# A change to a kernel

A Trainium2 kernel in raw Bass. Each change is traced through the code before it is run; then its result is given, and at the end why.

## The inputs

From the reference program:

~~~python
kernel_name = 'mk_macaron_d1_jaxref_r8_33ab12'
_drawn_inputs = setup_inputs
def setup_inputs(seed: int=0):
    np.random.seed(seed)
    _w = jnp.asarray
    def _L0_attn_setup():
        import jax, jax.numpy as jnp
        import numpy as np
        B, N, D = (4, 512, 128)
        EPS = 1e-05
        key = jax.random.key(seed)
        kx, kq, kk, kv, ka, kg, ko = jax.random.split(key, 7)
        s = D ** (-0.5)
        return {'x': jax.random.normal(kx, (B, N, D), dtype=jnp.float32), 'gamma': jnp.ones((D,), dtype=jnp.float32), 'wq': jax.random.normal(kq, (D, D), dtype=jnp.float32) * s, 'wk': jax.random.normal(kk, (D, D), dtype=jnp.float32) * s, 'wv': jax.random.normal(kv, (D, D), dtype=jnp.float32) * s, 'wa': jax.random.normal(ka, (D, 2 * D), dtype=jnp.float32) * s, 'wg': jax.random.normal(kg, (D, D), dtype=jnp.float32) * s, 'wo': jax.random.normal(ko, (D, D), dtype=jnp.float32) * s}
    _L0_attn_in = _L0_attn_setup()
    def _L0_ffn_setup():
        import jax, jax.numpy as jnp
        import numpy as np
        BLOCK = 16
        _GRID = jnp.array([0.0, 0.5, 1.0, 1.5, 2.0, 3.0, 4.0, 6.0], dtype=jnp.float32)
        _MID = jnp.array([0.25, 0.75, 1.25, 1.75, 2.5, 3.5, 5.0], dtype=jnp.float32)
        def fp4_quant_dequant(x):
            shape = x.shape
            xb = x.reshape(shape[:-1] + (shape[-1] // BLOCK, BLOCK))
            scale = jnp.max(jnp.abs(xb), axis=-1, keepdims=True) / 6.0
            scale = jnp.maximum(scale, jnp.float32(1e-12))
            xn = xb / scale
            idx = jnp.searchsorted(_MID, jnp.abs(xn))
            q = _GRID[idx] * jnp.sign(xn) * scale
            return q.reshape(shape)
        def fp4_linear(x, w):
            xq = fp4_quant_dequant(x)
            wq = fp4_quant_dequant(w)
            return jnp.einsum('bsk,nk->bsn', xq, wq)
        key = jax.random.key(seed)
        k1, k2, k3, k4 = jax.random.split(key, 4)
        H, I = (128, 352)
        x = jax.random.normal(k1, (4, 512, H), dtype=jnp.float32)
        w_gate = jax.random.normal(k2, (I, H), dtype=jnp.float32) * 0.02
        w_up = jax.random.normal(k3, (I, H), dtype=jnp.float32) * 0.02
        w_down = jax.random.normal(k4, (H, I), dtype=jnp.float32) * 0.02
        return {'x': x, 'w_gate': w_gate, 'w_up': w_up, 'w_down': w_down}
    _L0_ffn_in = _L0_ffn_setup()
    _d = {'L0_attn_x': _L0_attn_in['x'], 'L0_attn_gamma': _L0_attn_in['gamma'], 'L0_attn_wq': _L0_attn_in['wq'], 'L0_attn_wk': _L0_attn_in['wk'], 'L0_attn_wv': _L0_attn_in['wv'], 'L0_attn_wa': _L0_attn_in['wa'], 'L0_attn_wg': _L0_attn_in['wg'], 'L0_attn_wo': _L0_attn_in['wo'], 'L0_ffn_w_gate': _L0_ffn_in['w_gate'], 'L0_ffn_w_up': _L0_ffn_in['w_up'], 'L0_ffn_w_down': _L0_ffn_in['w_down']}
    _x0 = _d['L0_attn_x']
    _d['L0_attn_x'] = jax.random.normal(jax.random.fold_in(jax.random.key(seed), 1), (8, 256, 128), dtype=_x0.dtype)
    del _x0
    return _d
def setup_inputs(seed=0):
    import zlib
    import numpy as np
    out = dict(_drawn_inputs(seed))
    spreads = {'L0_attn_gamma': (1.0, 0.2)}
    factors = {'L0_ffn_w_gate': 4.936, 'L0_ffn_w_up': 4.626, 'L0_ffn_w_down': 4.722}
    for name, (base, spread) in spreads.items():
        noise = np.random.default_rng([zlib.crc32(name.encode()), seed]).standard_normal(out[name].shape)
        drawn = base * np.exp(spread * noise) if base else spread * noise
        out[name] = jnp.asarray(drawn.astype(out[name].dtype))
    for name, factor in factors.items():
        out[name] = (out[name] * factor).astype(out[name].dtype)
    return out
~~~

## The kernel

This version passes the check below. Parts that the changes do not touch are left out, as marked.

~~~python
from contextlib import ExitStack
import concourse.bass as bass
import numpy as np
from concourse import mybir
ALU = mybir.AluOpType
ACT = mybir.ActivationFunctionType
AX = mybir.AxisListType
F32 = mybir.dt.float32
BF16 = mybir.dt.bfloat16
I32 = mybir.dt.int32
P = 128
BANK = 512
BLOCK = 16
# ... lines 14 to 26 left out
def macaron(nc, x, gamma, wq, wk, wv, wa, wg, wo, w_gate, w_up, w_down, out):
    B, N, D = x.shape
    I = w_gate.shape[0]
    assert D == P and N == 2 * P
    TILES = B * N // P
    PAIRS = TILES // 2
    PD = 2 * D
    PI = 2 * I
    QC = PD + PI
    QB = QC // BLOCK
    CH = [(c, min(P, I - c)) for c in range(0, I, P)]
    NCH = len(CH)
# ... lines 39 to 43 left out
    CHUNK = BANK
    CHUNKS = B * N // CHUNK
# ... lines 46 to 52 left out
    with ExitStack() as ctx:
        def sb(name, shape, dt=F32):
            return ctx.enter_context(nc.sbuf_tensor(name, shape, dt))
        def sem(name):
            return ctx.enter_context(nc.semaphore(name))
        psum = ctx.enter_context(nc.psum_tensor("psum", [P, 8, BANK], F32))
        x_tok = sb("x_tok", [P, TILES, D])
        ident = sb("ident", [P, P])
# ... lines 61 to 65 left out
        w_amax = sb("w_amax", [P, W_COLS // BLOCK])
        w_nscale = sb("w_nscale", [P, W_COLS // BLOCK])
        w_inv = sb("w_inv", [P, W_COLS // BLOCK])
        w_sq = sb("w_sq", [P, W_COLS], BF16)
        w_round = sb("w_round", [P, W_COLS])
        gate_T = sb("gate_T", [P, I])
        up_T = sb("up_T", [P, I])
        down_T = sb("down_T", [P, NCH, D])
        gamma_col = sb("gamma_col", [P, 1])
        gamma_s = sb("gamma_s", [P, 1])
        proj_raw = sb("proj_raw", [P, 6, D])
        proj_w = sb("proj_w", [P, 6, D])
        wo_sb = sb("wo_sb", [P, D])
# ... lines 79 to 87 left out
        q_nscale = sb("q_nscale", [P, 3, QB])
        q_inv = sb("q_inv", [P, 2, QB])
        q_val = sb("q_val", [P, 2, QC])
        q_round = sb("q_round", [P, 2, QC])
        q_fp4 = sb("q_fp4", [P, 2, QC])
        pre_T = sb("pre_T", [P, AHEAD, PD])
        xh_T = sb("xh_T", [P, 2, 2, NCH + 1, P])
        silu = sb("silu", [P, 2, 2, I])
        L = B * N
        a_T = sb("a_T", [P, AHEAD, PD])
# ... lines 98 to 115 left out
        GATE, UP, TT, SQ, DN = 0, 1, 3, 5, 7
        up_ps = psum[:, UP:UP + 2, 0:I]
        down_ps = psum[:, DN, 0:PD].rearrange("p (t d) -> p t d", d=D)
        sq_ps = psum[:, SQ:SQ + 2, :].rearrange("p b n -> p (b n)").bitcast(I32)
        A_RI, A_QK, A_VG = (0, 5), (1, 6), (2, 3)
        A_XT = 4
        W_RI, W_QK, W_VG = (0, 1), (2, 3), (4, 5)
        LOW, HIGH = (4, 1, 0, 3), (5, 6, 2, 7)
        OUT = HIGH
# ... lines 125 to 157 left out
        q_scaled = sem("q_scaled")
        q_inverse = sem("q_inverse")
        q_valued = sem("q_valued")
        q_squared = sem("q_squared")
        q_added = sem("q_added")
        q_rounded = sem("q_rounded")
        q_fp4ed = sem("q_fp4ed")
        q_turned = sem("q_turned")
        q_T_ready = sem("q_T_ready")
        gate_done = sem("gate_done")
        up_done = sem("up_done")
# ... lines 169 to 174 stand in the diff
        last_rounded = sem("last_rounded")
        last_fp4ed = sem("last_fp4ed")
        last_turned = sem("last_turned")
        last_T_ready = sem("last_T_ready")
        last_down = sem("last_down")
        last_out = sem("last_out")
        ffn_added = sem("ffn_added")
        a_normed = sem("a_normed")
# ... lines 183 to 218 left out
        attn_added = sem("attn_added")
        def pair_of(f, j):
            return f * PAIRS + j
# ... lines 222 to 225 left out
        def round_of_x(f, j):
            if j >= AHEAD:
                return round_of(f, j - AHEAD)
            return batch(f, [first <= j < first + n for first, n in BATCHES[f]].index(True))
        def cols_of(s):
            return (0 if s + AHEAD < PAIRS else PD), QC
        def q_slot(f, s):
            return (len(BATCHES[f]) + s) % 2
# ... lines 234 to 239 stand in the diff
            return slice(PD + t * I, PD + (t + 1) * I)
        def batch_bank(f, b):
            return TT + (b % 2 if f == 0 else 1)
        def norm_count(f, j):
            return 2 * (j // 2 + 1) + f * 2 * (CHUNKS + PAIRS)
        def blocks(ap):
            return ap.rearrange("p (b k) -> p b k", k=BLOCK)
        def spread(ap, n):
            return ap.unsqueeze(2).to_broadcast([P, n, BLOCK])
        block = ctx.enter_context(nc.Block())
        @block.sync
        def _(sp):
            for n in range(LOADS):
                sp.dma_start(x_tok[:, n * TL:(n + 1) * TL, :], x_v[:, n * TL:(n + 1) * TL, :]).then_inc(x_in[n], 16)
                if n == 0:
                    sp.dma_start(w_raw[:, NCH * D:(2 * NCH - 1) * D].rearrange("p (c k) -> p c k", k=D),
                                 w_up[0:(NCH - 1) * P, :].rearrange("(c p) k -> p c k", p=P)).then_inc(w_in, 16)
                    sp.dma_start(w_raw[0:REST, (2 * NCH - 1) * D:2 * NCH * D], w_up[(NCH - 1) * P:I, :]).then_inc(w_in, 16)
# ... lines 258 to 260 left out
            for n, w in enumerate((wq, wk, wv, wg)):
# ... lines 262 to 264 left out
            for i in range(LAST):
                sp.wait_ge(ffn_added, pair_of(1, i) + 1)
                sp.dma_start(out_v[:, 2 * i:2 * i + 2, :], x_tok[:, 2 * i:2 * i + 2, :]).then_inc(out_done, 16)
            sp.wait_ge(last_out, 1)
            sp.dma_start(out_v[:, 2 * LAST, :], x_tok[:, 2 * LAST, :]).then_inc(out_done, 16)
            sp.wait_ge(out_done, 16 * (PAIRS + 1))
        @block.tensor
        def _(pe):
            def turn_batch(f, b):
                q, (first, n) = batch(f, b), BATCHES[f][b]
                pe.wait_ge(q_fp4ed, q + 1)
                wait(pe, q_T_ready, q)
                if f > 0:
                    pe.wait_ge(y_ready, 1)
                for k in range(2 * n):
                    mm = nc.tensor.transpose(psum[:, batch_bank(f, b), k * P:(k + 1) * P], q_fp4[:, b % 2, k * D:(k + 1) * D],
                                             ident[:, :])
                mm.then_inc(q_turned, 1)
            def turn(f, s):
                q, slot = round_of(f, s), q_slot(f, s)
                carried = s + AHEAD - PAIRS
                pe.wait_ge(q_fp4ed, q + 1)
                pe.wait_ge(q_T_ready, q)
                if f == 0 and carried >= 0:
                    pe.wait_ge(a_normed, 2 * carried + 2)
                    wait(pe, a_T_ready, carried)
                if f > 0 and s == 0:
                    pe.wait_ge(y_ready, 4)
                for t in range(2):
                    if f == 0 or carried < 0:
                        nc.tensor.transpose(psum[:, TT + t, NCH * P:(NCH + 1) * P], q_fp4[:, slot, t * D:(t + 1) * D], ident[:, :])
                    for c, (at, n) in enumerate(CH):
                        mm = nc.tensor.transpose(psum[0:n, TT + t, c * P:(c + 1) * P],
                                                 q_fp4[:, slot, PD + t * I + at:PD + t * I + at + n], ident[:, :])
                mm.then_inc(q_turned, 1)
            def x_T(j, t):
                if j < AHEAD:
                    return pre_T[:, j, t * P:(t + 1) * P]
                return xh_T[:, j % 2, t, NCH, :]
            def gate_mm(f, j, t):
                if t == 0:
                    pe.wait_ge(q_T_ready, round_of_x(f, j) + 1)
                    if f > 0 and j == 0:
                        pe.wait_ge(y_ready, 3)
                wait(pe, silu_ready, 2 * pair_of(f, j) + t)
                nc.tensor.matmul(psum[:, GATE, 0:I], x_T(j, t), gate_T[:, :], start=True, stop=True).then_inc(gate_done, 1)
            def up_mm(f, j):
                wait(pe, hid_ready, pair_of(f, j))
                if f > 0 and j == 0:
                    pe.wait_ge(y_ready, 2)
                    pe.wait_ge(attn_added, 3)
                for t in range(2):
                    mm = nc.tensor.matmul(psum[:, UP + t, 0:I], x_T(j, t), up_T[:, :], start=True, stop=True)
                mm.then_inc(up_done, 1)
            def down_mm(f, s):
                pe.wait_ge(q_T_ready, round_of(f, s) + 1)
                wait(pe, ffn_added, pair_of(f, s))
                if f > 0 and s == 0:
                    pe.wait_ge(attn_added, 4)
                for t in range(2):
                    for c, (at, n) in enumerate(CH):
                        mm = nc.tensor.matmul(psum[:, DN, t * D:(t + 1) * D], xh_T[0:n, s % 2, t, c, :], down_T[0:n, c, :],
                                              start=(c == 0), stop=(c == NCH - 1))
                mm.then_inc(down_ready, 1)
            def turn_down_weights():
                pe.wait_ge(w_fp4ed, 3)
                for c, (at, n) in enumerate(CH):
                    mm = nc.tensor.transpose(psum[0:n, DN, c * P:(c + 1) * P],
                                             w_raw[:, GU_COLS + at:GU_COLS + at + n], ident[:, :])
                mm.then_inc(w_turned, 1)
            def turn_a(i):
                pe.wait_ge(a_normed, 2 * i + 2)
                wait(pe, a_T_ready, i)
                for t in range(2):
                    at = (2 * i + t) * D
                    mm = nc.tensor.transpose(psum[:, A_XT, t * P:(t + 1) * P], a_norm[:, at:at + D], ident[:, :])
                mm.then_inc(a_turned, 1)
            def project_part(bank, i, weights):
                for half, w in enumerate(weights):
                    mm = nc.tensor.matmul(psum[:, bank[i % 2], half * N:(half + 1) * N], proj_w[:, w, :],
                                          a_T[:, i % AHEAD, :], start=True, stop=True)
                return mm
            def project_ri(i):
                pe.wait_ge(a_T_ready, i + 1)
                if i == 0:
                    pe.wait_ge(proj_ready, 1)
                    pe.wait_ge(silu_ready, 2 * PAIRS)
                if i == 1:
                    pe.wait_ge(q_rounded, FIRST_ROUND[1])
# ... lines 354 to 361 left out
            def project_vg(i):
                if i == 1:
                    pe.wait_ge(q_T_ready, FIRST_ROUND[1])
# ... lines 365 to 368 left out
            def project_x(c):
                pe.wait_ge(scanned, 2 * c + 2)
                nc.tensor.matmul(psum[:, OUT[c], :], ident[:, :],
                                 x_tok[:, c * CHUNK_TILES:(c + 1) * CHUNK_TILES, :].rearrange("p t d -> p (t d)"),
                                 start=True, stop=False, skip_group_check=True)
            def project_out(c):
                pe.wait_ge(y_ready, c + 1)
                for t in range(CHUNK_TILES):
                    at = c * CHUNK + t * P
                    mm = nc.tensor.matmul(psum[:, OUT[c], t * D:(t + 1) * D], y_out[:, at:at + P], wo_sb[:, :],
                                          start=False, stop=True, skip_group_check=True)
                mm.then_inc(attn_out, 1)
            def ffn_step(f, s):
                if s + 3 < PAIRS:
                    up_mm(f, s + 3)
                turn(f, s)
                if s + 3 < PAIRS:
                    gate_mm(f, s + 3, 1)
                down_mm(f, s)
                if s + 4 < PAIRS:
                    gate_mm(f, s + 4, 0)
            def turn_weights(m):
                for c, (at, n) in enumerate(CH):
                    mm = nc.tensor.transpose(psum[:, (GATE, UP)[m], at:at + n],
                                             w_raw[0:n, (m * NCH + c) * D:(m * NCH + c + 1) * D], ident[0:n, 0:n])
                mm.then_inc(w_turned, 1)
            pe.wait_ge(ident_ready, 1)
            pe.wait_ge(w_inverse, 1)
            for n in range(36):
                nc.tensor.transpose(psum[:, DN, 0:P], ident[:, :], ident[:, :])
# ... lines 399 to 409 left out
            up_mm(0, 0)
            gate_mm(0, 1, 0)
            gate_mm(0, 1, 1)
            up_mm(0, 1)
# ... lines 414 to 416 left out
            up_mm(0, 2)
# ... lines 418 to 420 left out
            for n in range(12):
                nc.tensor.transpose(psum[:, DN, 0:P], ident[:, :], ident[:, :])
# ... lines 423 to 427 left out
            turn(0, PAIRS - 2)
            project_ri(1)
            project_qk(1)
            turn(0, PAIRS - 1)
            project_ri(2)
            down_mm(0, PAIRS - 2)
# ... lines 434 to 437 left out
            down_mm(0, PAIRS - 1)
# ... lines 439 to 448 left out
            pe.wait_ge(gate_copied, PAIRS)
            pe.wait_ge(qk_copied, PAIRS)
            for c in range(CHUNKS - 1):
                project_x(c)
                project_out(c)
            turn_batch(1, 0)
            gate_mm(1, 0, 0)
            up_mm(1, 0)
# ... lines 457 to 470 stand in the diff
                pe.wait_ge(last_fp4ed, t + 1)
                pe.wait_ge(q_rounded, LAST_ROUND)
                for c, (at, n) in enumerate(CH):
# ... lines 474 to 485 stand in the diff
                    mm = nc.tensor.matmul(psum[:, LAST_DN[t], 0:D], xh_T[0:n, LAST % 2, t, c, :], down_T[0:n, c, :],
                                          start=(c == 0), stop=(c == NCH - 1))
                mm.then_inc(last_down, 1)
        @block.scalar
        def _(act):
            def square_weights(n, a, b):
                act.wait_ge(w_valued, n)
                nc.scalar.activation(w_sq[:, a:b], w_raw[:, a:b], ACT.Square, scale=SQUARE_SCALE).then_inc(w_squared, 1)
            def turned_weights(m):
                act.wait_ge(w_turned, m + 1)
                nc.scalar.copy((gate_T, up_T)[m][:, :], psum[:, (GATE, UP)[m], 0:I]).then_inc(w_ready, 1)
            def down_weights():
                act.wait_ge(w_turned, 3)
                nc.scalar.copy(down_T[:, 0:NCH - 1, :], psum[:, DN, 0:(NCH - 1) * P].rearrange("p (c n) -> p c n", n=D)
                               ).then_inc(w_ready, 1)
                nc.scalar.copy(down_T[0:REST, NCH - 1, :], psum[0:REST, DN, (NCH - 1) * P:NCH * P]).then_inc(w_ready, 1)
            def norm_x(f, j, slot, at):
                act.wait_ge(norm_ready, norm_count(f, j))
                for t in range(2):
                    tile = 2 * j + t
                    nc.scalar.activation(q_in[:, slot, at + t * D:at + (t + 1) * D], x_tok[:, tile, :], ACT.Identity,
                                         scale=norm_scale[:, tile:tile + 1], bias=norm_shift[:, tile:tile + 1]
                                         ).then_inc(x_normed, 1)
            def square_batch(f, b):
                q, n = batch(f, b), BATCHES[f][b][1] * PD
                act.wait_ge(q_valued, q + 1)
                wait(act, q_rounded, q - 1)
                if f > 0:
                    act.wait_ge(attn_added, b + 1)
                nc.scalar.activation(sq_ps[:, b % 2 * CHUNK:b % 2 * CHUNK + n], q_val[:, b % 2, 0:n], ACT.Square,
                                     scale=FOURTH_SCALE).then_inc(q_squared, 1)
            def square(f, s):
                q, (lo, hi) = round_of(f, s), cols_of(s)
                act.wait_ge(q_valued, q + 1)
                act.wait_ge(q_rounded, q)
                nc.scalar.activation(sq_ps[:, lo:hi], q_val[:, q_slot(f, s), lo:hi], ACT.Square,
                                     scale=FOURTH_SCALE).then_inc(q_squared, 1)
            def copy_batch(f, b):
                first, n = BATCHES[f][b]
                act.wait_ge(q_turned, batch(f, b) + 1)
                nc.scalar.copy(pre_T[:, first:first + n, :].rearrange("p j n -> p (j n)"), psum[:, batch_bank(f, b), 0:n * PD]
                               ).then_inc(q_T_ready, 1)
            def copy(f, s):
                act.wait_ge(q_turned, round_of(f, s) + 1)
                n = NCH + 1 if s + AHEAD < PAIRS else NCH
                nc.scalar.copy(xh_T[:, s % 2, :, 0:n, :].rearrange("p t c k -> p t (c k)"), psum[:, TT:TT + 2, 0:n * P]
                               ).then_inc(q_T_ready, 1)
            def silu_gate(f, j, t):
                act.wait_ge(gate_done, 2 * pair_of(f, j) + t + 1)
                wait(act, hid_ready, pair_of(f, j) - 1)
                nc.scalar.activation(silu[:, j % 2, t, :], psum[:, GATE, 0:I], ACT.Silu).then_inc(silu_ready, 1)
            def norm_a(i):
                act.wait_ge(norm_ready, 2 * (CHUNKS + i + 1))
                slot = q_slot(0, PAIRS - AHEAD + i)
                for t in range(2):
                    tile = 2 * i + t
                    out = q_fp4[:, slot, t * D:(t + 1) * D] if i < AHEAD else a_norm[:, tile * D:(tile + 1) * D]
                    nc.scalar.activation(out, x_tok[:, tile, :], ACT.Identity, scale=norm_scale[:, tile:tile + 1],
                                         bias=norm_shift[:, tile:tile + 1]).then_inc(a_normed, 1)
            def copy_a(i):
                if i < AHEAD:
                    act.wait_ge(q_turned, round_of(0, PAIRS - AHEAD + i) + 1)
                    turned = psum[:, TT:TT + 2, NCH * P:(NCH + 1) * P]
                else:
                    act.wait_ge(a_turned, i - AHEAD + 1)
                    wait(act, vg_done, i - AHEAD + 1)
                    turned = psum[:, A_XT, 0:PD].rearrange("p (t k) -> p t k", t=2)
                nc.scalar.copy(a_T[:, i % AHEAD, :].rearrange("p (t k) -> p t k", t=2), turned).then_inc(a_T_ready, 1)
# ... lines 554 to 559 left out
            def take_qk(i):
                act.wait_ge(qk_done, i + 1)
                nc.scalar.copy(qk[:, :, i * N:(i + 1) * N], psum[:, A_QK[i % 2], :].rearrange("p (h n) -> p h n", h=2)
                               ).then_inc(qk_copied, 1)
            def take_gate(i):
                act.wait_ge(vg_done, i + 1)
                nc.scalar.copy(gate[:, i * N:(i + 1) * N], psum[:, A_VG[i % 2], N:2 * N]).then_inc(gate_copied, 1)
            def magnitude(i):
                at = slice(i * N, (i + 1) * N)
# ... lines 569 to 571 left out
            def norm_later(f, s):
                if s + AHEAD < PAIRS:
                    norm_x(f, s + AHEAD, q_slot(f, s), 0)
            def ffn_step(f, s):
                copy(f, s)
                if f == 0 and s + AHEAD >= PAIRS:
                    copy_a(s + AHEAD - PAIRS)
                if s + 3 < PAIRS:
                    silu_gate(f, s + 3, 1)
                if s + 4 < PAIRS:
                    silu_gate(f, s + 4, 0)
                if f == 0 and 0 <= s + AHEAD + 1 - PAIRS < AHEAD:
                    norm_a(s + AHEAD + 1 - PAIRS)
                if s + 2 < PAIRS:
                    square(f, s + 2)
            act.dma_start(w_raw[:, 0:(NCH - 1) * D].rearrange("p (c k) -> p c k", k=D),
                          w_gate[0:(NCH - 1) * P, :].rearrange("(c p) k -> p c k", p=P)).then_inc(w_in, 16)
            act.dma_start(w_raw[0:REST, (NCH - 1) * D:NCH * D], w_gate[(NCH - 1) * P:I, :]).then_inc(w_in, 16)
# ... lines 590 to 618 left out
            silu_gate(0, 2, 1)
            norm_later(0, 2)
            silu_gate(0, 3, 0)
            square(0, 1)
# ... lines 623 to 629 left out
            copy(0, PAIRS - 2)
# ... lines 631 to 635 left out
            copy(0, PAIRS - 1)
# ... lines 637 to 664 left out
            def turn_fraction(c):
                at = slice(c * CHUNK, (c + 1) * CHUNK)
# ... lines 667 to 675 left out
                if c == 3:
                    act.wait_ge(kv_ready, PAIRS)
                    act.wait_ge(ffn_added, PAIRS)
# ... lines 679 to 684 left out
            def waves(c):
                at = slice(c * CHUNK, (c + 1) * CHUNK)
# ... lines 687 to 692 left out
            def silu_late(c):
                at = slice(c * CHUNK, (c + 1) * CHUNK)
# ... lines 695 to 713 left out
            def x_back(c):
                act.wait_ge(attn_out, c + 1)
                nc.scalar.copy(x_tok[:, c * CHUNK_TILES:(c + 1) * CHUNK_TILES, :].rearrange("p t d -> p (t d)"),
                               psum[:, OUT[c], :]).then_inc(attn_added, 1)
            x_back(0)
            norm_x(1, 0, 0, 0)
            norm_x(1, 1, 0, PD)
            x_back(1)
            square_batch(1, 0)
            norm_x(1, 2, 1, 0)
            norm_x(1, 3, 1, PD)
            x_back(2)
            copy_batch(1, 0)
            square_batch(1, 1)
# ... lines 728 to 741 stand in the diff
            norm_later(1, 3)
            for s in range(LAST - 2):
                ffn_step(1, s)
            copy(1, LAST - 2)
            act.wait_ge(hid_ready, 2 * PAIRS)
            for t in range(2):
# ... lines 748 to 754 stand in the diff
                nc.scalar.copy(xh_T[:, LAST % 2, t, 0:NCH, :].rearrange("p c k -> p (c k)"), psum[:, SQ + t, 0:NCH * P]
                               ).then_inc(last_T_ready, 1)
            act.wait_ge(last_out, 2)
            act.dma_start(out_v[:, 2 * LAST + 1, :], x_tok[:, 2 * LAST + 1, :]).then_inc(out_done, 16)
        @block.gpsimd
        def _(pool):
            def layer_norm_scale(f, c):
                n = CHUNK_TILES
                at = slice(c * n, (c + 1) * n)
                turned = f * CHUNKS + c + 1
# ... lines 765 to 767 left out
                nc.gpsimd.tensor_scalar(norm_shift[:, at], mean_var[:, at, 0], -1.0, None, ALU.mult).then_inc(mean_turned, 1)
# ... lines 769 to 772 left out
                nc.gpsimd.tensor_tensor(norm_shift[:, at], norm_shift[:, at], norm_scale[:, at], ALU.mult
                                        ).then_inc(norm_ready, 1)
            def value(q, slot, lo, hi):
                n = (hi - lo) // BLOCK
                pool.wait_ge(q_inverse, q + 1)
                nc.gpsimd.tensor_tensor(blocks(q_val[:, slot, lo:hi]), blocks(q_in[:, slot, lo:hi]),
                                        spread(q_inv[:, slot, lo // BLOCK:hi // BLOCK], n), ALU.mult).then_inc(q_valued, 1)
            def fp4(q, slot, lo, hi):
                n = (hi - lo) // BLOCK
                pool.wait_ge(q_rounded, q + 1)
                pool.wait_ge(q_scaled, 2 * q + 2)
                wait(pool, q_turned, q - 1)
                nc.gpsimd.tensor_tensor(blocks(q_fp4[:, slot, lo:hi]), blocks(q_round[:, slot, lo:hi]),
                                        spread(q_nscale[:, q % 3, lo // BLOCK:hi // BLOCK], n), ALU.mult).then_inc(q_fp4ed, 1)
            def w_value(n, a, b):
                pool.wait_ge(w_inverse, n)
                nc.gpsimd.tensor_tensor(blocks(w_raw[:, a:b]), blocks(w_raw[:, a:b]),
                                        spread(w_inv[:, a // BLOCK:b // BLOCK], (b - a) // BLOCK), ALU.mult
                                        ).then_inc(w_valued, 1)
            def down_fp4():
# ... lines 793 to 795 left out
                nc.gpsimd.tensor_tensor(blocks(w_raw[:, a:b]), blocks(w_round[:, a:b]),
                                        spread(w_nscale[:, a // BLOCK:b // BLOCK], (b - a) // BLOCK), ALU.mult
                                        ).then_inc(w_fp4ed, 1)
            def attn_norm_scale(i):
                at = slice(2 * i, 2 * i + 2)
                pool.wait_ge(pair_varied, 2 * i + 2)
                nc.gpsimd.tensor_scalar(pair_sq[:, i, :], pair_mean_var[:, i, :, 1], D + EPS, EPS * EPS,
                                        ALU.mult, ALU.add).then_inc(norm_squared, 1)
                nc.gpsimd.tensor_scalar(norm_shift[:, at], pair_mean_var[:, i, :, 0], -1.0, None, ALU.mult
                                        ).then_inc(mean_turned, 1)
                pool.wait_ge(norm_squared, CHUNKS + i + 1)
                nc.gpsimd.tensor_tensor(norm_scale[:, at], pair_sq[:, i, :], minus_half[:, 0:2], ALU.pow
                                        ).then_inc(norm_ready, 1)
                pool.wait_ge(mean_turned, CHUNKS + i + 1)
                pool.wait_ge(norm_ready, 2 * (CHUNKS + i) + 1)
                nc.gpsimd.tensor_tensor(norm_shift[:, at], norm_shift[:, at], norm_scale[:, at], ALU.mult
                                        ).then_inc(norm_ready, 1)
            def value_batch(f, b):
                value(batch(f, b), b % 2, 0, BATCHES[f][b][1] * PD)
            def fp4_batch(f, b):
                fp4(batch(f, b), b % 2, 0, BATCHES[f][b][1] * PD)
            def ffn_step(f, d):
                if d < PAIRS:
                    value(round_of(f, d), q_slot(f, d), *cols_of(d))
                if f == 0 and d in (5, 6):
                    attn_norm_scale(d - 4)
                if 1 <= d <= PAIRS:
                    fp4(round_of(f, d - 1), q_slot(f, d - 1), *cols_of(d - 1))
# ... lines 824 to 828 left out
            nc.gpsimd.memset(ident[:, :], 0.0).then_inc(ident_zero, 1)
# ... lines 830 to 833 left out
            nc.gpsimd.affine_select(out=ident[:, :], in_=ident[:, :], compare_op=ALU.not_equal, fill=1.0,
# ... lines 835 to 842 left out
            nc.gpsimd.tensor_scalar(gamma_s[:, :], gamma_col[:, :], float(np.float32(np.sqrt(D))), None, ALU.mult
# ... lines 844 to 855 left out
            def gated(c):
                at = slice(c * CHUNK, (c + 1) * CHUNK)
                pool.wait_ge(qk_copied, 2 * c + 2)
                pool.wait_ge(gate_ready, c + 1)
                nc.gpsimd.tensor_tensor(q_gate[:, at], q_gate[:, at], gate[:, at], ALU.mult).then_inc(q_gate_ready, 1)
# ... lines 861 to 864 left out
            def denominator(i):
                at = slice(i * N, (i + 1) * N)
                pool.wait_ge(radius_ready, i + 1)
                nc.gpsimd.tensor_tensor(denom[:, at], radii[:, 0, at], radius[:, at], ALU.add).then_inc(denom_ready, 1)
            def half_tangent(i):
                at = slice(i * N, (i + 1) * N)
                pool.wait_ge(inverse_ready, i + 1)
                pool.wait_ge(y_half_ready, i + 1)
                nc.gpsimd.tensor_tensor(tangent[:, at], y_half[:, at], denom[:, at], ALU.mult).then_inc(tangent_ready, 1)
            def half_turns(c, odd):
                at = slice(c * CHUNK, (c + 1) * CHUNK)
# ... lines 876 to 879 left out
                nc.gpsimd.tensor_scalar(by_two, below, float(sign * np.pi / 2), float(-sign * np.pi / 4), ALU.mult, ALU.add
# ... lines 881 to 906 left out
                half_turns(c, 0)
                half_turns(c, 1)
            def sine_kv(c):
                at = slice(c * CHUNK, (c + 1) * CHUNK)
                pool.wait_ge(sin_ready, c + 1)
                nc.gpsimd.tensor_tensor(y_half[:, at], kv[:, at], sine[:, at], ALU.mult).then_inc(kv_sined, 1)
            def sine_back(c):
                at = slice(c * CHUNK, (c + 1) * CHUNK)
                pool.wait_ge(scanned, 2 * c + 1)
# ... lines 916 to 923 stand in the diff
            sine_back(1)
            layer_norm_scale(1, 0)
            gated(2)
            sine_back(2)
            value_batch(1, 0)
            layer_norm_scale(1, 1)
            gated(3)
            fp4_batch(1, 0)
            value_batch(1, 1)
            layer_norm_scale(1, 2)
            sine_back(3)
# ... lines 935 to 937 left out
            value(round_of(1, 1), q_slot(1, 1), *cols_of(1))
            fp4(round_of(1, 0), q_slot(1, 0), *cols_of(0))
            for d in range(2, LAST):
                ffn_step(1, d)
            pool.wait_ge(q_inverse, LAST_ROUND + 1)
            n = I // BLOCK
            for t in range(2):
                at = last_cols(t)
# ... lines 946 to 959 stand in the diff
            nc.vector.memset(w_raw[REST:P, (NCH - 1) * D:NCH * D], 0.0).then_inc(w_pad, 1)
            nc.vector.memset(w_raw[REST:P, (2 * NCH - 1) * D:2 * NCH * D], 0.0).then_inc(w_pad, 1)
            def chunk_stats(f, c):
                done = f * CHUNKS + c
                wait(dve, varied, done * CHUNK_TILES)
                for t in range(CHUNK_TILES):
                    nc.vector.bn_stats(stats[:, t, :], x_tok[:, c * CHUNK_TILES + t, :]).then_inc(stated, 1)
                for t in range(CHUNK_TILES):
                    dve.wait_ge(stated, done * CHUNK_TILES + t + 1)
                    nc.vector.bn_aggr(mean_var[:, c * CHUNK_TILES + t, :], stats[:, t, :]).then_inc(varied, 1)
            def block_amax(amax, src):
                return nc.vector.tensor_reduce(amax, blocks(src), AX.X, ALU.max, apply_absolute_value=True)
# ... lines 972 to 975 left out
            def scales(q, slot, lo, hi):
                a, b = lo // BLOCK, hi // BLOCK
                if lo < PD:
# ... lines 979 to 981 left out
                nc.vector.tensor_scalar(q_inv[:, slot, a:b], q_amax[:, slot, a:b], 4 * SIXTH * TIE_DOWN,
                                        4 * SCALE_MIN * TIE_DOWN, ALU.mult, ALU.max).then_inc(q_scaled, 1)
                wait(dve, q_fp4ed, q - 2)
                nc.vector.tensor_scalar(q_nscale[:, q % 3, a:b], q_amax[:, slot, a:b], -4 * SIXTH, -4 * SCALE_MIN,
                                        ALU.mult, ALU.min).then_inc(q_scaled, 1)
                dve.wait_ge(q_scaled, 2 * q + 1)
                nc.vector.reciprocal(q_inv[:, slot, a:b], q_inv[:, slot, a:b]).then_inc(q_inverse, 1)
            scales.x_tiles = {}
            for f in range(2):
                for b, (first, n) in enumerate(BATCHES[f]):
                    scales.x_tiles[batch(f, b)] = 2 * pair_of(f, first + n)
                for s in range(PAIRS - AHEAD):
                    scales.x_tiles[round_of(f, s)] = 2 * pair_of(f, s + AHEAD + 1)
            def rounding(q, slot, lo, hi, sq):
                dve.wait_ge(q_squared, q + 1)
                wait(dve, q_fp4ed, q - 1)
                round_add(q_round[:, slot, lo:hi], sq, q_val[:, slot, lo:hi], MAGIC / 4).then_inc(q_added, 1)
                dve.wait_ge(q_added, q + 1)
                round_subtract(q_round[:, slot, lo:hi], sq, MAGIC / 4).then_inc(q_rounded, 1)
            def batch_scales(f, b):
                scales(batch(f, b), b % 2, 0, BATCHES[f][b][1] * PD)
            def batch_rounding(f, b):
                n = BATCHES[f][b][1] * PD
                rounding(batch(f, b), b % 2, 0, n, sq_ps[:, b % 2 * CHUNK:b % 2 * CHUNK + n])
            def hidden(f, j):
                dve.wait_ge(silu_ready, 2 * pair_of(f, j) + 2)
                dve.wait_ge(up_done, pair_of(f, j) + 1)
                nc.vector.tensor_tensor(q_in[:, q_slot(f, j), PD:QC].rearrange("p (t n) -> p t n", t=2), silu[:, j % 2, :, :], up_ps,
                                        ALU.mult).then_inc(hid_ready, 1)
            def leave(f, j):
                at = x_tok[:, 2 * j:2 * j + 2, :]
                dve.wait_ge(down_ready, pair_of(f, j) + 1)
                nc.vector.scalar_tensor_tensor(out=at, in0=down_ps, scalar=0.5, in1=at, op0=ALU.mult, op1=ALU.add
                                               ).then_inc(ffn_added, 1)
            def attn_stats(i):
                dve.wait_ge(ffn_added, i + 1)
# ... lines 1018 to 1022 left out
            def after_hidden(f, d):
                if d < PAIRS:
                    dve.wait_ge(hid_ready, pair_of(f, d) + 1)
                    scales(round_of(f, d), q_slot(f, d), *cols_of(d))
                if d >= 3:
                    leave(f, d - 3)
                if 1 <= d <= PAIRS:
                    lo, hi = cols_of(d - 1)
                    rounding(round_of(f, d - 1), q_slot(f, d - 1), lo, hi, sq_ps[:, lo:hi])
# ... lines 1032 to 1037 left out
            def weights(n, a, b):
                ba, bb = a // BLOCK, b // BLOCK
                w, amax, nscale, inv = w_raw[:, a:b], w_amax[:, ba:bb], w_nscale[:, ba:bb], w_inv[:, ba:bb]
                def w_amax_scale():
                    block_amax(amax, w).then_inc(w_amaxed, 1)
                    dve.wait_ge(w_amaxed, n)
                    nc.vector.tensor_scalar(nscale, amax, -SIXTH, -SCALE_MIN, ALU.mult, ALU.min).then_inc(w_scaled, 1)
                    nc.vector.tensor_scalar(inv, amax, SIXTH * TIE_DOWN, SCALE_MIN * TIE_DOWN, ALU.mult, ALU.max
# ... lines 1046 to 1055 left out
            def gate_up_fp4(m):
                a, b = m * NCH * D, (m + 1) * NCH * D
                dve.wait_ge(w_rounded, 1)
                nc.vector.tensor_tensor(blocks(w_raw[:, a:b]), blocks(w_round[:, a:b]),
                                        spread(w_nscale[:, a // BLOCK:b // BLOCK], (b - a) // BLOCK), ALU.mult
                                        ).then_inc(w_fp4ed, 1)
            def side_imag(i):
                at, slot = slice(i * N, (i + 1) * N), i % 2
# ... lines 1064 to 1067 left out
                nc.vector.tensor_tensor(y_half[:, at], side[:, at], psum[:, A_RI[slot], N:2 * N], ALU.mult
                                        ).then_inc(y_half_ready, 1)
            def keys_values(i):
                at, slot = slice(i * N, (i + 1) * N), i % 2
                dve.wait_ge(qk_copied, i + 1)
                dve.wait_ge(gate_copied, i + 1)
                nc.vector.tensor_tensor(kv[:, at], qk[:, 1, at], psum[:, A_VG[slot], 0:N], ALU.mult
                                        ).then_inc(kv_ready, 1)
            def inverse(i):
                at = slice(i * N, (i + 1) * N)
# ... lines 1078 to 1126 left out
            def angle(c):
                at = slice(c * CHUNK, (c + 1) * CHUNK)
# ... lines 1129 to 1135 left out
            def fraction(c):
                at = slice(c * CHUNK, (c + 1) * CHUNK)
                dve.wait_ge(whole_ready, c + 1)
                dve.wait_ge(angle_ready, c + 1)
                nc.vector.scalar_tensor_tensor(out=turns[:, at], in0=psum[:, LOW[c], :].bitcast(I32), scalar=float(-np.pi),
                                               in1=tangent[:, at], op0=ALU.mult, op1=ALU.add).then_inc(frac_ready, 1)
# ... lines 1142 to 1152 left out
            def cosine_kv(c):
                at = slice(c * CHUNK, (c + 1) * CHUNK)
                dve.wait_ge(cos_ready, c + 1)
                nc.vector.tensor_tensor(denom[:, at], kv[:, at], psum[:, LOW[c], :], ALU.mult).then_inc(kv_cosined, 1)
            def scans(c):
                at = slice(c * CHUNK, (c + 1) * CHUNK)
                dve.wait_ge(coef_cut, c + 1)
                dve.wait_ge(kv_sined, c + 1)
                nc.vector.tensor_tensor_scan(tangent[:, at], psum[:, HIGH[c], :], y_half[:, at], 0.0, ALU.mult, ALU.add
                                             ).then_inc(scanned, 1)
                dve.wait_ge(kv_cosined, c + 1)
                nc.vector.tensor_tensor_scan(recip[:, at], psum[:, HIGH[c], :], denom[:, at], 0.0, ALU.mult, ALU.add
                                             ).then_inc(scanned, 1)
            def recombine(c):
                at = slice(c * CHUNK, (c + 1) * CHUNK)
                low = psum[:, LOW[c], :]
# ... lines 1169 to 1174 stand in the diff
                nc.vector.tensor_tensor(low, low, y_half[:, at], ALU.add).then_inc(y_sum, 1)
                dve.wait_ge(y_sum, c + 1)
                nc.vector.tensor_tensor(y_out[:, at], low, q_gate[:, at], ALU.mult).then_inc(y_ready, 1)
            def add_attn(c):
                dve.wait_ge(attn_added, c + 1)
                chunk_stats(1, c)
            cosine_kv(0)
# ... lines 1182 to 1188 stand in the diff
            cosine_kv(2)
            scans(2)
            batch_scales(1, 0)
            add_attn(1)
            recombine(2)
            batch_rounding(1, 0)
            batch_scales(1, 1)
            add_attn(2)
            cosine_kv(3)
            scans(3)
            batch_rounding(1, 1)
            recombine(3)
            ffn_step(1, 0)
# ... lines 1202 to 1207 stand in the diff
                at = last_cols(t)
                dve.wait_ge(last_squared, t + 1)
# ... lines 1210 to 1215 stand in the diff
                dve.wait_ge(last_down, t + 1)
                nc.vector.scalar_tensor_tensor(out=at, in0=psum[:, LAST_DN[t], 0:D], scalar=0.5, in1=at, op0=ALU.mult, op1=ALU.add
                                               ).then_inc(last_out, 1)
_INS = ["L0_attn_x", "L0_attn_gamma", "L0_attn_wq", "L0_attn_wk", "L0_attn_wv", "L0_attn_wa", "L0_attn_wg", "L0_attn_wo",
        "L0_ffn_w_gate", "L0_ffn_w_up", "L0_ffn_w_down"]
_OUTS = [((8, 256, 128), "float32")]
def kernel(**inputs):
    import numpy as _np
# ... lines 1224 to 1232 left out
    for i, (shape, dtype) in enumerate(_OUTS):
# ... lines 1234 to 1238 left out
~~~

## The check

Each version is built for the chip and then run in the instruction-level simulator with its race detector on. The run must end, and the outputs must be finite and agree with the reference within bounds. A version can fail by a data race, a semaphore race, a deadlock, NaN or inf, wrong values, a read of memory that it has not written, or a refusal by the build. The simulator fills memory that was never written with NaN and refuses most reads of bytes that still belong to an earlier tile. The race detector takes semaphore waits and drains, with what follows from them, as order. Queue order serves between TensorE's matmuls and transposes, except in the row-tile case below; on another engine it does not order a compute instruction's write after an earlier compute instruction's read, whatever the distance. It also counts as data races, when nothing orders them, two engines on one PSUM bank and 32-partition quadrant, reads included; two matmuls from different row tiles of one tiling mode into one bank and quadrant; and two Pool instructions in which different Q7 cores both read or both write the same 16 partitions, the cores being counted from each operand's start partition. A wait on an engine's compute instruction covers its earlier compute instructions. Most reads of SBUF or PSUM bytes last written under another tensor's name are refused, padding included.

## Change 1, to the kernel above

~~~diff
--- before.py
+++ after.py
@@ -169,6 +169,8 @@
         silu_ready = sem("silu_ready")
         hid_ready = sem("hid_ready")
         down_ready = sem("down_ready")
+        sixth_turned = sem("sixth_turned")
+        sixth_T_ready = sem("sixth_T_ready")
         last_valued = sem("last_valued")
         last_squared = sem("last_squared")
         last_added = sem("last_added")
@@ -234,6 +236,7 @@
         LAST = PAIRS - 1
         LAST_ROUND = round_of(1, LAST)
         LAST_SLOT = q_slot(1, LAST)
+        SIXTH_SLOT = q_slot(1, LAST - 1)
         last_sq = [psum[:, UP + t, 0:I].bitcast(I32) for t in range(2)]
         LAST_DN = (GATE, TT)
         def last_cols(t):
@@ -457,14 +460,17 @@
             gate_mm(1, 0, 1)
             project_x(CHUNKS - 1)
             gate_mm(1, 1, 0)
+            project_out(CHUNKS - 1)
             gate_mm(1, 1, 1)
+            up_mm(1, 1)
             turn_batch(1, 1)
-            project_out(CHUNKS - 1)
             gate_mm(1, 2, 0)
-            up_mm(1, 1)
             gate_mm(1, 2, 1)
             gate_mm(1, 3, 0)
             up_mm(1, 2)
+            pe.wait_ge(attn_added, 4)
+            for n in range(14):
+                nc.tensor.transpose(psum[:, DN, 0:P], ident[:, :], ident[:, :])
             for s in range(LAST - 1):
                 ffn_step(1, s)
             def turn_last(t):
@@ -474,12 +480,35 @@
                     mm = nc.tensor.transpose(psum[0:n, SQ + t, c * P:(c + 1) * P],
                                              q_fp4[:, LAST_SLOT, PD + t * I + at:PD + t * I + at + n], ident[:, :])
                 mm.then_inc(last_turned, 1)
-            turn(1, LAST - 1)
+            def turn_sixth(t):
+                pe.wait_ge(q_fp4ed, LAST_ROUND)
+                pe.wait_ge(q_T_ready, LAST_ROUND - 1)
+                for c, (at, n) in enumerate(CH):
+                    mm = nc.tensor.transpose(psum[0:n, TT + t, c * P:(c + 1) * P],
+                                             q_fp4[:, SIXTH_SLOT, PD + t * I + at:PD + t * I + at + n], ident[:, :])
+                mm.then_inc(q_turned if t else sixth_turned, 1)
+            def down_sixth(t):
+                if t == 0:
+                    pe.wait_ge(sixth_T_ready, 1)
+                    pe.wait_ge(ffn_added, pair_of(1, LAST - 1))
+                else:
+                    pe.wait_ge(q_T_ready, LAST_ROUND)
+                for c, (at, n) in enumerate(CH):
+                    mm = nc.tensor.matmul(psum[:, DN, t * D:(t + 1) * D], xh_T[0:n, (LAST - 1) % 2, t, c, :], down_T[0:n, c, :],
+                                          start=(c == 0), stop=(c == NCH - 1))
+                if t == 1:
+                    mm.then_inc(down_ready, 1)
+            def idle(n):
+                for _ in range(n):
+                    nc.tensor.transpose(psum[:, GATE, 0:P], ident[:, :], ident[:, :])
+            pe.wait_ge(silu_ready, 4 * PAIRS)
+            idle(6)
+            turn_sixth(0)
+            turn_sixth(1)
+            down_sixth(0)
             turn_last(0)
-            down_mm(1, LAST - 1)
+            down_sixth(1)
             turn_last(1)
-            pe.wait_ge(silu_ready, 4 * PAIRS)
-            pe.wait_ge(q_T_ready, LAST_ROUND)
             for t in range(2):
                 pe.wait_ge(last_T_ready, t + 1)
                 for c, (at, n) in enumerate(CH):
@@ -728,14 +757,14 @@
             silu_gate(1, 0, 0)
             silu_gate(1, 0, 1)
             norm_later(1, 0)
+            silu_gate(1, 1, 0)
+            x_back(3)
+            silu_gate(1, 1, 1)
             norm_later(1, 1)
-            silu_gate(1, 1, 0)
-            silu_gate(1, 1, 1)
             copy_batch(1, 1)
-            x_back(3)
             silu_gate(1, 2, 0)
+            square(1, 0)
             silu_gate(1, 2, 1)
-            square(1, 0)
             silu_gate(1, 3, 0)
             norm_later(1, 2)
             square(1, 1)
@@ -748,7 +777,12 @@
                 act.wait_ge(last_valued, t + 1)
                 nc.scalar.activation(last_sq[t], q_val[:, LAST_SLOT, last_cols(t)], ACT.Square,
                                      scale=FOURTH_SCALE).then_inc(last_squared, 1)
-            copy(1, LAST - 1)
+            act.wait_ge(sixth_turned, 1)
+            nc.scalar.copy(xh_T[:, (LAST - 1) % 2, 0, 0:NCH, :].rearrange("p c k -> p (c k)"), psum[:, TT, 0:NCH * P]
+                           ).then_inc(sixth_T_ready, 1)
+            act.wait_ge(q_turned, LAST_ROUND)
+            nc.scalar.copy(xh_T[:, (LAST - 1) % 2, 1, 0:NCH, :].rearrange("p c k -> p (c k)"), psum[:, TT + 1, 0:NCH * P]
+                           ).then_inc(q_T_ready, 1)
             act.wait_ge(down_ready, 2 * PAIRS - 2)
             for t in range(2):
                 act.wait_ge(last_turned, t + 1)
@@ -916,8 +950,8 @@
                 nc.gpsimd.tensor_tensor(y_half[:, at], sine[:, at], tangent[:, at], ALU.mult).then_inc(sin_back, 1)
             sine_kv(0)
             sine_kv(1)
+            sine_back(0)
             gated(0)
-            sine_back(0)
             sine_kv(2)
             sine_kv(3)
             gated(1)
@@ -946,14 +980,12 @@
                 nc.gpsimd.tensor_tensor(blocks(q_val[:, LAST_SLOT, at]), blocks(q_in[:, LAST_SLOT, at]),
                                         spread(q_inv[:, LAST_SLOT, at.start // BLOCK:at.stop // BLOCK], n), ALU.mult
                                         ).then_inc(last_valued, 1)
-            fp4(LAST_ROUND - 1, q_slot(1, LAST - 1), *cols_of(LAST - 1))
             pool.wait_ge(q_turned, LAST_ROUND - 1)
-            for t in range(2):
-                at = last_cols(t)
-                pool.wait_ge(last_rounded, t + 1)
-                nc.gpsimd.tensor_tensor(blocks(q_fp4[:, LAST_SLOT, at]), blocks(q_round[:, LAST_SLOT, at]),
-                                        spread(q_nscale[:, LAST_ROUND % 3, at.start // BLOCK:at.stop // BLOCK], n), ALU.mult
-                                        ).then_inc(last_fp4ed, 1)
+            at = last_cols(0)
+            pool.wait_ge(last_rounded, 1)
+            nc.gpsimd.tensor_tensor(blocks(q_fp4[:, LAST_SLOT, at]), blocks(q_round[:, LAST_SLOT, at]),
+                                    spread(q_nscale[:, LAST_ROUND % 3, at.start // BLOCK:at.stop // BLOCK], n), ALU.mult
+                                    ).then_inc(last_fp4ed, 1)
         @block.vector
         def _(dve):
             nc.vector.memset(psum[REST:P, TT:TT + 2, (NCH - 1) * P:NCH * P], 0.0).then_inc(h_pad, 1)
@@ -1169,6 +1201,8 @@
                 dve.wait_ge(scanned, 2 * c + 2)
                 dve.wait_ge(kv_cosined, c + 1)
                 nc.vector.tensor_tensor(low, low, recip[:, at], ALU.mult).then_inc(cos_back, 1)
+                if c == 0:
+                    cosine_kv(1)
                 dve.wait_ge(cos_back, c + 1)
                 dve.wait_ge(sin_back, c + 1)
                 dve.wait_ge(q_gate_ready, c + 1)
@@ -1182,7 +1216,6 @@
             fraction(3)
             scans(0)
             recombine(0)
-            cosine_kv(1)
             scans(1)
             add_attn(0)
             recombine(1)
@@ -1202,6 +1235,13 @@
             add_attn(3)
             for d in range(1, PAIRS):
                 ffn_step(1, d)
+            at = slice(cols_of(LAST - 1)[0], cols_of(LAST - 1)[1])
+            dve.wait_ge(q_rounded, LAST_ROUND)
+            dve.wait_ge(q_scaled, 2 * LAST_ROUND)
+            dve.wait_ge(q_turned, LAST_ROUND - 1)
+            nc.vector.tensor_tensor(blocks(q_fp4[:, SIXTH_SLOT, at]), blocks(q_round[:, SIXTH_SLOT, at]),
+                                    spread(q_nscale[:, (LAST_ROUND - 1) % 3, at.start // BLOCK:at.stop // BLOCK],
+                                           2 * I // BLOCK), ALU.mult).then_inc(q_fp4ed, 1)
             leave(1, LAST - 2)
             dve.wait_ge(q_fp4ed, LAST_ROUND - 1)
             for t in range(2):
@@ -1210,6 +1250,12 @@
                 round_add(q_round[:, LAST_SLOT, at], last_sq[t], q_val[:, LAST_SLOT, at], MAGIC / 4).then_inc(last_added, 1)
                 dve.wait_ge(last_added, t + 1)
                 round_subtract(q_round[:, LAST_SLOT, at], last_sq[t], MAGIC / 4).then_inc(last_rounded, 1)
+            dve.wait_ge(last_rounded, 2)
+            dve.wait_ge(q_turned, LAST_ROUND - 1)
+            dve.wait_ge(last_fp4ed, 1)
+            nc.vector.tensor_tensor(blocks(q_fp4[:, LAST_SLOT, at]), blocks(q_round[:, LAST_SLOT, at]),
+                                    spread(q_nscale[:, LAST_ROUND % 3, at.start // BLOCK:at.stop // BLOCK], I // BLOCK),
+                                    ALU.mult).then_inc(last_fp4ed, 1)
             leave(1, LAST - 1)
             for t in range(2):
                 at = x_tok[:, 2 * LAST + t, :]
~~~

### Trace

1. The hunks, in order:
- Semaphores `sixth_turned` and `sixth_T_ready` are added.
- `SIXTH_SLOT = q_slot(1, LAST - 1)` is added.
- PE, start of layer 1: `project_out(3)` and `up_mm(1, 1)` move earlier. A wait on `attn_added` and 14 transposes into DN (bank 7) are added.
- PE, tail: `turn(1, 6)` and `down_mm(1, 6)` are split per tile into `turn_sixth`/`down_sixth`. `idle(6)` writes GATE (bank 0), and the waits on `silu_ready` and `q_T_ready` move.
- ACT, start: `x_back(3)`, `norm_later(1, 1)` and `square(1, 0)` move.
- ACT, tail: `copy(1, 6)` is split in two.
- Pool: `sine_back(0)` goes before `gated(0)`. The fp4 of round (1,6) and of the last tile 1 are removed.
- DVE: `cosine_kv(1)` moves inside `recombine(0)`, and the two fp4 products taken from Pool are added.

2. Sizes. B·N = 2048, TILES 16, PAIRS 8, PD 256, I 352, QC 960, LAST 7, REST 96. The code places `turn_batch(1, 1)` before `gate_mm(1, 2, 0)`, and the ACT sequence norms pairs 0 to 3 in two batches, so AHEAD is 4. Then `q_slot(1, 6)` = (2+6)%2 = 0 and LAST_SLOT = 1. Call LAST_ROUND R; round (1,6) is R-1 and round (1,5) is R-2.

3. Can the new PE/ACT order at the start lock up? PE: gate(1,0,0), up(1,0), gate(1,0,1), project_x(3), gate(1,1,0), project_out(3), gate(1,1,1), up(1,1), turn_batch(1,1). ACT: silu(1,0,0), silu(1,0,1), norm_later(1,0), silu(1,1,0), x_back(3), silu(1,1,1). `project_out(3)` needs `y_ready` 4 from `recombine(3)`. On DVE that stands after `batch_rounding(1, 1)`, which needs `square_batch(1, 1)`; ACT issued that earlier. `x_back(3)` then needs `attn_out` 4, and PE reaches it with only silu(1,0,1) required by gate(1,1,0). No cycle so far.

4. `up_mm(1, 1)` waits for `hid_ready` 9, from `hidden(1, 0)`, which needs `silu_ready` 18 and `up_done` 9; both come before. It reads `pre_T[:, 1]`, delivered by `copy_batch(1, 0)`, for which gate(1,0,0) already waited. Banks 1 and 2 are free: `up_mm(1, 0)` waited for `y_ready` 2 and `attn_added` 3. The body of DVE's `ffn_step` is left out, but neither `hidden(1, 0)` nor `scales` for round (1,0) has a printed wait on `copy_batch(1, 1)`, which now follows `up_mm(1, 1)`.

5. The rest of ACT's start. `copy_batch(1, 1)` precedes silu(1,2,0), whose gate matmul needs that copy. `square(1, 0)` now precedes silu(1,2,1); it needs `q_valued` for round (1,0) and `q_rounded` of batch 1, neither resting on silu(1,2,1). `norm_later(1, 1)` writes `q_in` slot 1, columns 0:256; `square_batch(1, 1)` waited for `q_valued`, so Pool's reads are over. `norm_later(1, 2)` writes slot 0 and still follows `square(1, 0)`, which carries the same wait. Pool's lines 935-937 are left out. The before order needed `copy_batch(1, 1)` ahead of `x_back(3)`, and the after order asks less of `x_back(3)`.

6. The 14 transposes in bank 7: OUT[3] is 7, and `x_back(3)` reads it. `pe.wait_ge(attn_added, 4)` follows that read, and `down_mm(1, 0)` afterwards starts its groups with `start=True`. The accumulation of `project_x(3)`/`project_out(3)` has only bank 0 work between its halves, so no foreign start clears its bits; by the Trainium skill's PSUM page a start clears only its own bank and quadrants.

7. Attention reordering. `sine_back(0)` waits for `scanned` 1, from `scans(0)`. That needs `kv_sined` 1 (`sine_kv(0)`, earlier on Pool) and `coef_cut`. The only printed wait on `q_gate_ready` is in `recombine`, after `scans(0)`. `cosine_kv(1)` inside `recombine(0)` needs `cos_ready` 2 before `y_ready` 1. ACT's producing lines are left out; no printed line makes them depend on `y_ready`. `kv_cosined` still counts 0, 1, 2, 3 in DVE order, and `scans(1)` still follows.

8. DVE's new fp4 of round (1,6). `at` = 256:960, 44 blocks; `q_nscale` blocks 16:60 are 44; `2 * I // BLOCK` is 44. All operands are SBUF from partition 0. `wait_ge(q_rounded, R)` covers the rounding and, being a DVE instruction, its earlier writes. `q_turned` ≥ R-1 means `turn(1, 5)` is done, hence also `turn(1, 4)`, the last reader of slot 0. That wait can be met: PE's `turn(1, 5)` needs Pool's fp4 of (1,5), in its `ffn_step` with d = 6, and `copy(1, 4)`.

9. Two engines now increment `q_fp4ed`: is a wait ambiguous? Pool's last increment brings it to R-1. `turn(1, 5)` waits for `q_fp4ed` R-1, and DVE waits for that turn before issuing its increment to R. So the increments are ordered, and the later `dve.wait_ge(q_fp4ed, LAST_ROUND - 1)` can be met only through Pool's. That wait still protects `q_round` slot 1 from Pool's read in round (1,5).

10. The last tiles. Pool writes `q_fp4` slot 1, columns 256:608, after `q_turned` R-1 and `last_rounded` 1; the latter, on DVE, also covers the earlier `q_nscale` write. After the DVE loop, `at` is `last_cols(1)`, 608:960, 22 blocks, matching `I // BLOCK`. `dve.wait_ge(last_fp4ed, 1)` orders Pool's increment before DVE's second.

11. PE tail in PSUM. `idle(6)` writes bank 0 after `silu_ready` 32, the final silu read. `turn_sixth` writes banks 3 and 4 after `q_T_ready` R-1, that is after `copy(1, 5)`. ACT reads bank 3 after `sixth_turned` while PE may write bank 4: different banks. `xh_T` slot 0 was last read by `down_mm(1, 4)`, earlier on PE than `sixth_turned`. `down_sixth(0)` waits for `ffn_added` 14, from `leave(1, 5)`, so bank 7 is free. `down_sixth(1)` starts columns 128:256 when the first group is complete; the data of columns 0:128 stay. Its wait on `q_T_ready` R also replaces the removed one that guarded bank 3 for LAST_DN[1].

12. Tail cycle test. `turn_last(0)` stands before `down_sixth(1)` and needs `last_fp4ed` 1: Pool, from `last_rounded` 1, from DVE's loop, from ACT's squares, from `last_valued`. DVE reaches the loop after `leave(1, 5)`, needing `down_ready` 14 from `down_mm(1, 5)`, already passed. ACT squares before its split copies and so does not wait for `sixth_turned` first. `leave(1, 6)` needs `down_ready` 15, which `down_sixth(1)` gives; `turn_last(1)` needs `last_fp4ed` 2, which DVE gives before `leave(1, 6)`. It closes.

13. ACT's last copies wait for `down_ready` 14, freeing `xh_T` slot 1, and read bank 5 while `turn_last(1)` writes bank 6. `turn_last` keeps its `q_rounded` R wait for the squares in banks 5 and 6.

14. Weighing: no fault was found. The riskiest new access is DVE's write and increment for round (1,6), closed by `dve.wait_ge(q_turned, LAST_ROUND - 1)`. What remains is the left-out ACT wave code and DVE `ffn_step`. The forecast is a pass.

Verdict before the run: it passes the check (chance of passing: 86 in 100).

### Result

The version passed the check. It also gave the right result on a Trainium2 chip.

## Why change 1 passed

A near version failed with a semaphore race:

~~~text
SemaphoreRace: DVE (I-2300) increments semaphore 142:q_fp4ed from 19 to 20 and is not ordered after PE (I-702)'s wait for it >= 19, which can be met by Pool (I-1578) (incremented it to 19) and also by this update: on hardware the wait may pass after either.
~~~

From that version to this one:

~~~diff
--- before.py
+++ after.py
@@ -1239,5 +1239,5 @@
             dve.wait_ge(q_rounded, LAST_ROUND)
             dve.wait_ge(q_scaled, 2 * LAST_ROUND)
-            dve.wait_ge(q_turned, LAST_ROUND - 2)
+            dve.wait_ge(q_turned, LAST_ROUND - 1)
             nc.vector.tensor_tensor(blocks(q_fp4[:, SIXTH_SLOT, at]), blocks(q_round[:, SIXTH_SLOT, at]),
                                     spread(q_nscale[:, (LAST_ROUND - 1) % 3, at.start // BLOCK:at.stop // BLOCK],
~~~

The riskiest point is that `q_fp4ed` now has two incrementing engines. Pool's last increment, for round (1,5), brings it to 19. DVE's new product for round (1,6) brings it to 20, so `LAST_ROUND` is 20. `turn(1, 5)` waits through `pe.wait_ge(q_fp4ed, q + 1)` for 19, a wait that DVE's increment would also satisfy.

The line that holds is `dve.wait_ge(q_turned, LAST_ROUND - 1)`. `q_turned` reaches 19 only with `turn(1, 5)`, whose wait has then already passed.

In the near version that line read `LAST_ROUND - 2`. 18 is reached with `turn(1, 4)`, which is enough for the data, being the last reader of `q_fp4` slot 0, but leaves the wait of `turn(1, 5)` open. The message names exactly this: DVE (I-2300) raises 142:q_fp4ed from 19 to 20, unordered after PE (I-702)'s wait for 19, which Pool (I-1578) can also meet. That I-702 belongs to `turn(1, 5)` follows from the value 19. The message faults a second engine's increment that could also meet a wait and is not ordered after that wait. Ordering it after the increment that the wait is meant for serves too: in the version that passed, DVE's raise of `last_fp4ed` to 2 has no printed order after the wait for 1 in `turn_last(0)`, but `dve.wait_ge(last_fp4ed, 1)` puts it after Pool's. In the near version no printed wait of DVE puts its increment after Pool's raise to 19 either.

In the kernel before the change, the printed increments of `q_fp4ed` all came from Pool.

The trace in hindsight. The forecast was right. Step 9 decided it: "DVE waits for that turn before issuing its increment to R", with R = 20, the ordering whose absence the near version's message reports. Step 8 correctly separated the data need, `turn(1, 4)`, from what the wait gives, `turn(1, 5)`. Steps 4 and 5 rested partly on left-out lines (DVE's `ffn_step`, Pool's lines), and step 7 on ACT's unprinted producers of `cos_ready`. The pass settles those doubts for the simulator, and the right result on the chip agrees.

To carry over. When a change moves one increment of a counting semaphore to another engine, check, for every lower-valued wait it could also meet, that it is ordered after that wait or after the other engine's increment that the wait is meant for; a wait that only frees the data buffer may be one step too low.
